# A change to a kernel

A Trainium2 kernel in Tile for eight cores. Each change is traced through the code before it is run; then its result is given, and at the end why.

## The inputs

From the reference program:

~~~python
kernel_name = 'mk_xattn_ffn_d1_seqx_r4_246e97'
~~~

The reference program's inputs, by name, type and shape, before any split over the cores:

~~~text
x: bfloat16 [2, 1024, 256]
ctx_1024: bfloat16 [2, 77, 256]
L0_xattn_Wq: bfloat16 [256, 256]
L0_xattn_bq: bfloat16 [256]
L0_xattn_Wk: bfloat16 [256, 256]
L0_xattn_bk: bfloat16 [256]
L0_ffn_Wr: bfloat16 [256, 8]
L0_ffn_W1: bfloat16 [8, 256, 1024]
L0_ffn_b1: bfloat16 [8, 1024]
L0_ffn_W2: bfloat16 [8, 1024, 256]
L0_ffn_b2: bfloat16 [8, 256]
~~~

## The kernel

This version passes the check below.

~~~python
from concourse import mybir
import concourse.bass as bass
from concourse.libnrt import PhysicalAddress, logical_to_physical_core_id
from concourse.replica_groups import get_dma_mask_from_physical
BF = mybir.dt.bfloat16
F32 = mybir.dt.float32
I16 = mybir.dt.int16
I32 = mybir.dt.int32
U32 = mybir.dt.uint32
PE_, ACT_, DVE_ = mybir.EngineType.PE, mybir.EngineType.Activation, mybir.EngineType.DVE
ALU = mybir.AluOpType
ACTF = mybir.ActivationFunctionType
AX = mybir.AxisListType
NC8 = ("core_a", "core_b", "hbm")
L = 77
C = 96
E = 8
def input_shard_spec():
    return {"x": (None, NC8, None)}
def kernel(tc, ins, outs):
    nc = tc.nc
    x, ctx = ins["x"], ins["ctx_1024"]
    Wq, bq, Wk, bk = (ins["L0_xattn_" + n] for n in ("Wq", "bq", "Wk", "bk"))
    Wr, W1, b1, W2, b2 = (ins["L0_ffn_" + n] for n in ("Wr", "W1", "b1", "W2", "b2"))
    out = outs[0]
    V, S, G, T = nc.vector, nc.scalar, nc.gpsimd, nc.tensor
    groups = [list(range(8))]
    with (
        tc.sbuf_pool(name="sb", bufs=1) as sb,
        tc.psum_pool(name="psy", bufs=1) as psy,
        tc.psum_pool(name="ps", bufs=6) as ps,
    ):
        cnt = [0]
        def sbt(shape, dt, name):
            return sb.tile(shape, dt, name=name)
        def pst(shape, dt=F32):
            cnt[0] += 1
            return ps.tile(shape, dt, tag="ps", name=f"ps{cnt[0]}")
        def scopy(o, i):
            S.activation(o, i, ACTF.Copy)
        ms = tc.manual_schedule()
        ms.__enter__()
        xt = sbt([128, 2, 256], BF, "xt")
        ct = sbt([L, 2, 256], BF, "ct")
        wq = sbt([128, 2, 256], BF, "wq")
        wk = sbt([128, 2, 256], BF, "wk")
        wr = sbt([128, 2, 8], BF, "wr")
        rqk = sbt([4, 128], BF, "rqk")
        rb1 = sbt([64, 128], BF, "rb1")
        b2r = sbt([8, 256], BF, "b2r")
        w1 = sbt([128, E, 2, 1024], BF, "w1")
        w2 = sbt([128, E, 8, 256], BF, "w2")
        nc.sync.dma_start(out=xt[:], in_=x.rearrange("b t d -> t b d"))
        nc.scalar.dma_start(out=wk[:], in_=Wk.rearrange("(k p) d -> p k d", p=128))
        nc.sync.dma_start(out=wq[:], in_=Wq.rearrange("(k p) d -> p k d", p=128))
        nc.scalar.dma_start(out=ct[:], in_=ctx.rearrange("b t d -> t b d"))
        nc.sync.dma_start(out=rqk[0:2, :], in_=bq.rearrange("(k p) -> k p", p=128))
        nc.scalar.dma_start(out=rqk[2:4, :], in_=bk.rearrange("(k p) -> k p", p=128))
        for e in range(E):
            nc.sync.dma_start(out=w1[:, e], in_=W1[e].rearrange("(k p) f -> p k f", p=128))
            nc.sync.dma_start(out=w2[:, e], in_=W2[e].rearrange("(k p) d -> p k d", p=128))
            if e == 1:
                nc.sync.dma_start(out=b2r[:], in_=b2[:, :])
        pid = nc.sync.partition_id()
        ident = sbt([128, 128], BF, "ident")
        ones = sbt([128, 128], BF, "ones")
        zeros = sbt([128, 128], BF, "zeros")
        pw = sbt([128, 2], F32, "pw")
        mean_w = sbt([128, 128], BF, "mean_w")
        eights = sbt([128, 128], BF, "eights")
        w8f = sbt([128, 8], F32, "w8f")
        w8r = sbt([1, 8], BF, "w8r")
        upper8 = sbt([128, 128], BF, "upper8")
        slot = sbt([128, E, C], I16, "slot")
        wrc = sbt([128, 2, 8], F32, "wrc")
        wrh = sbt([128, 2, 2, 9], BF, "wrh")
        V.memset(ones[:], 1.0)
        V.memset(zeros[:], 0.0)
        V.memset(pw[:], -0.5)
        V.memset(mean_w[:], 1.0 / 256)
        V.memset(eights[:], 8.0)
        V.memset(wrh[:, 0, :, 8:9], -1.0 / 256)
        V.memset(wrh[:, 1, :, 8:9], 0.0)
        G.affine_select(out=ident[:], in_=ones[:], compare_op=ALU.is_equal, fill=0.0,
                        base=0, pattern=[[-1, 128]], channel_multiplier=1)
        nc.gpsimd.dma_start(out=wr[:], in_=Wr.rearrange("(k p) e -> p k e", p=128))
        nc.gpsimd.dma_start(out=rb1[:], in_=b1.rearrange("e (k p) -> (e k) p", p=128))
        G.iota(w8f[:], pattern=[[-1, 8]], base=8, channel_multiplier=0,
               allow_small_or_imprecise_dtypes=True)
        G.tensor_copy(w8r[:], w8f[0:1, :])
        G.affine_select(out=upper8[:], in_=eights[:], compare_op=ALU.is_gt, fill=0.0,
                        base=0, pattern=[[1, 128]], channel_multiplier=-1)
        def warm(n):
            pw_ = pst([128, 64])
            for _ in range(n):
                T.matmul(pw_[:], ones[:], ones[:, 0:64], start=True, stop=True)
        fall = [sbt([128, 8, 256], BF, f"fall{b}") for b in range(2)]
        st = sbt([128, 2, 6], F32, "st")
        mv = sbt([128, 2, 2], F32, "mv")
        ve = sbt([128, 2], F32, "ve")
        r1 = sbt([128, 2], F32, "r1")
        xn = sbt([128, 2, 256], BF, "xn")
        xT = sbt([128, 2, 2, 128], BF, "xT")
        A = sbt([128, 2, 256], BF, "A")
        ctxT = sbt([128, 2, 2, L], BF, "ctxT")
        bqk = sbt([128, 4], BF, "bqk")
        b1c = sbt([128, 64], BF, "b1c")
        uv = sbt([128, 4], F32, "uv")
        vb = sbt([128, 2, 128], BF, "vb")
        M = sbt([128, 2, 2, L], BF, "M")
        xnT = sbt([128, 2, 2, 128], BF, "xnT")
        warm(36)
        for b in range(2):
            V.bn_stats(st[:, b], xt[:, b])
        for b in range(2):
            V.bn_aggr(mv[:, b], st[:, b])
        V.tensor_scalar(ve[:], mv[:, :, 1], 1e-5, None, ALU.add)
        G.tensor_tensor(r1[:], ve[:], pw[:], ALU.pow)
        px = pst([128, 2, 2, 128], BF)
        for b in range(2):
            for k in range(2):
                T.transpose(px[:, b, k, :], xt[:, b, k * 128:(k + 1) * 128], ident[:])
        scopy(xT[:], px[:])
        warm(10)
        pas = [None, None]
        for m in (1, 0):
            pas[m] = pst([128, 256])
            for k in range(2):
                T.matmul(pas[m][:], wk[:, k, m * 128:(m + 1) * 128], wq[:, k, :], start=(k == 0), stop=(k == 1))
        V.tensor_scalar(A[:, 1, :], pas[1][:], 1.0 / 32, None, ALU.mult)
        S.activation(A[:, 0, :], pas[0][:], ACTF.Copy, scale=1.0 / 32)
        pr = pst([128, 4], BF)
        T.transpose(pr[:], rqk[:], ident[:4, :4])
        pc = pst([128, 2, 2, L + 1], BF)
        for k in range(2):
            for b in range(2):
                T.transpose(pc[:, k, b, 0:L], ct[:, b, k * 128:(k + 1) * 128], ident[:L, :L])
        scopy(ctxT[:], pc[:, :, :, 0:L])
        pwr = pst([128, 8])
        for k in range(2):
            T.matmul(pwr[:], mean_w[:], wr[:, k, :], start=(k == 0), stop=(k == 1))
        V.tensor_copy(bqk[:], pr[:])
        puv = pst([128, 4])
        for m in range(2):
            for k in range(2):
                T.matmul(puv[:, m:m + 1], wk[:, k, m * 128:(m + 1) * 128], bqk[:, k:k + 1], start=(k == 0), stop=(k == 1))
        for m in range(2):
            for k in range(2):
                T.matmul(puv[:, 2 + m:3 + m], wq[:, k, m * 128:(m + 1) * 128], bqk[:, 2 + k:3 + k], start=(k == 0), stop=(k == 1))
        G.tensor_scalar(xn[:, 1], xt[:, 1], mv[:, 1, 0:1], r1[:, 1:2], ALU.subtract, ALU.mult)
        V.tensor_scalar(xn[:, 0], xt[:, 0], mv[:, 0, 0:1], r1[:, 0:1], ALU.subtract, ALU.mult)
        V.tensor_scalar(uv[:], puv[:], 1.0 / 32, None, ALU.mult)
        V.tensor_tensor(wrc[:], wr[:], pwr[:].unsqueeze(1).to_broadcast([128, 2, 8]), ALU.subtract)
        V.tensor_copy(wrh[:, 0, :, 0:8], wrc[:])
        V.tensor_tensor(wrh[:, 1, :, 0:8], wrc[:], wrh[:, 0, :, 0:8], ALU.subtract)
        G.tensor_copy(vb[:], uv[:, 0:2].unsqueeze(2).to_broadcast([128, 2, 128]))
        warm(4)
        pxn = pst([128, 2, 2, 128], BF)
        for k in range(2):
            T.transpose(pxn[:, 0, k, :], xn[:, 0, k * 128:(k + 1) * 128], ident[:])
        pm = pst([128, 2, 2, L])
        for m in range(2):
            for k in range(2):
                T.matmul(pm[:, m, :, :], A[:, k, m * 128:(m + 1) * 128], ctxT[:, k, :, :], start=(k == 0), stop=(k == 1))
        for k in range(2):
            T.transpose(pxn[:, 1, k, :], xn[:, 1, k * 128:(k + 1) * 128], ident[:])
        S.activation(M[:, 0], pm[:, 0], ACTF.Identity, bias=uv[:, 2:3])
        S.activation(M[:, 1], pm[:, 1], ACTF.Identity, bias=uv[:, 3:4])
        V.tensor_copy(xnT[:], pxn[:])
        G.iota(slot[:], pattern=[[-1, E], [8, C]], base=8, channel_multiplier=0)
        g = sbt([L, 2, 2, 9], BF, "g")
        pg = pst([L, 2, 9])
        for b in range(2):
            for i in range(4):
                k, h_ = i // 2, i % 2
                T.matmul(pg[:, b, :], ctxT[:, k, b, :], wrh[:, h_, k, :], start=(i == 0), stop=(i == 3))
        warm(6)
        psc = pst([128, 2, L])
        for b in range(2):
            for k in range(2):
                T.matmul(psc[:, b], xnT[:, b, k, :], M[:, k, b, :], start=(k == 0), stop=False)
            for k in range(2):
                T.matmul(psc[:, b], vb[:, k, :], ctxT[:, k, b, :], start=False, stop=(k == 1))
        nmx = sbt([128, 2], F32, "nmx")
        Pe = sbt([128, 2, L], F32, "Pe")
        P = sbt([128, 2, L], BF, "P")
        sm = sbt([128, 2], F32, "sm")
        rs = sbt([128, 2], F32, "rs")
        PT = sbt([L, 2, 128], BF, "PT")
        V.tensor_copy(g[:, 0], pg[:])
        V.tensor_reduce(nmx[:], psc[:], AX.X, ALU.max, negate=True)
        V.tensor_tensor(g[:, 1], pg[:], g[:, 0], ALU.subtract)
        for b in range(2):
            S.activation(Pe[:, b], psc[:, b], ACTF.Exp, bias=nmx[:, b:b + 1], accum_out=sm[:, b:b + 1])
        pys = [psy.tile([128, 256], F32, name=f"py{b}") for b in range(2)]
        for b in range(2):
            T.matmul(pys[b][:], ident[:], xt[:, b], start=True, stop=False, skip_group_check=True)
        plg = pst([128, 2, 9])
        T.matmul(plg[:], zeros[:], ones[:, 0:18], start=True, stop=False, skip_group_check=True)
        for b in range(2):
            for i in range(4):
                k, h_ = i // 2, i % 2
                T.matmul(plg[:, b], xT[:, b, k, :], wrh[:, h_, k, :], start=False, stop=False, skip_group_check=True)
        warm(18)
        V.reciprocal(rs[:], sm[:])
        V.tensor_tensor(P[:], Pe[:], rs[:].unsqueeze(2).to_broadcast([128, 2, L]), ALU.mult)
        ppt = pst([L, 2, 128], BF)
        for b in range(2):
            T.transpose(ppt[:, b], P[:, b], ident[:])
        V.tensor_copy(PT[:], ppt[:])
        warm(6)
        for b in range(2):
            for h_ in range(2):
                T.matmul(plg[:, b], PT[:, b], g[:, h_, b, :], start=False, stop=(h_ == 1), skip_group_check=True)
        for b in range(2):
            T.matmul(pys[b][:], PT[:, b], ct[:, b, :], start=False, stop=False, skip_group_check=True)
        warm(20)
        lm = sbt([128, 2], F32, "lm")
        ew = sbt([128, 2, 8], F32, "ew")
        code = sbt([128, 2], F32, "code")
        oh = sbt([128, 2, 8], BF, "oh")
        ohr = sbt([128, 2, 8], F32, "ohr")
        pos = sbt([128, 2], F32, "pos")
        nmu = sbt([128, 2], F32, "nmu")
        mu = sbt([128, 2], F32, "mu")
        nmr = sbt([128, 1], F32, "nmr")
        lg = sbt([128, 2, 8], F32, "lg")
        sq = sbt([128, 256], F32, "sq")
        ssq = sbt([128, 2], F32, "ssq")
        ve2 = sbt([128, 2], F32, "ve2")
        r2 = sbt([128, 2], F32, "r2")
        h = sbt([128, 2, 256], BF, "h")
        nb2 = sbt([128, 2], F32, "nb2")
        el = sbt([128, 2, 8], F32, "el")
        pe = sbt([128, 2], F32, "pe")
        pmx = sbt([128, 2], F32, "pmx")
        ohg = sbt([128, 2, 8], BF, "ohg")
        Sm = sbt([128, 2, E, C], BF, "Sm")
        Sg = sbt([128, 2, E, C], BF, "Sg")
        V.tensor_copy(nmu[:], plg[:, :, 8])
        V.tensor_reduce(lm[:], plg[:, :, 0:8], AX.X, ALU.max)
        for b in range(2):
            S.activation(sq[:], pys[b][:], ACTF.Square, bias=nmu[:, b:b + 1], accum_out=ssq[:, b:b + 1])
        for b in range(2):
            V.scalar_tensor_tensor(ew[:, b], plg[:, b, 0:8], lm[:, b:b + 1], w8f[:], ALU.is_equal, ALU.mult)
        V.tensor_reduce(code[:], ew[:], AX.X, ALU.max)
        V.tensor_tensor(oh[:], w8f[:].unsqueeze(1).to_broadcast([128, 2, 8]),
                        code[:].unsqueeze(2).to_broadcast([128, 2, 8]), ALU.is_equal)
        V.tensor_scalar(mu[:], nmu[:], -1.0, None, ALU.mult)
        V.tensor_copy(lg[:], plg[:, :, 0:8])
        V.tensor_scalar(ve2[:], ssq[:], 1.0 / 256, 1e-5, ALU.mult, ALU.add)
        G.tensor_tensor(r2[:], ve2[:], pw[:], ALU.pow)
        prk = pst([128, 2, 8])
        T.matmul(prk[:], zeros[:], ones[:, 0:16], start=True, stop=False, skip_group_check=True)
        for b in range(2):
            T.matmul(prk[:, b], ones[0:1, :], w8r[:], start=False, stop=False, skip_group_check=True)
        T.matmul(prk[:, 1], eights[:], oh[:, 0], start=False, stop=False, skip_group_check=True)
        for b in range(2):
            T.matmul(prk[:, b], upper8[:], oh[:, b], start=False, stop=True, skip_group_check=True)
        warm(16)
        prb = pst([128, 64], BF)
        T.transpose(prb[:], rb1[:], ident[:64, :64])
        pcnt = pst([128, 8])
        for b in range(2):
            T.matmul(pcnt[:], ones[:], oh[:, b], start=(b == 0), stop=(b == 1))
        warm(24)
        for b in range(2):
            V.tensor_tensor_reduce(ohr[:, b], oh[:, b], prk[:, b], 1.0, 0.0, ALU.mult, ALU.add, pos[:, b:b + 1])
        for b in range(2):
            V.tensor_scalar(Sm[:, b], slot[:], pos[:, b:b + 1], None, ALU.is_equal)
        V.tensor_tensor(nmr[:], nmu[:, 1:2], r2[:, 1:2], ALU.mult)
        S.activation(h[:, 1], pys[1][:], ACTF.Identity, bias=nmr[:], scale=r2[:, 1:2])
        V.tensor_scalar(h[:, 0], pys[0][:], mu[:, 0:1], r2[:, 0:1], ALU.subtract, ALU.mult)
        V.scalar_tensor_tensor(nb2[:], lm[:], -1.0, r2[:], ALU.mult, ALU.mult)
        for b in range(2):
            S.activation(el[:, b], lg[:, b], ACTF.Exp, bias=nb2[:, b:b + 1], scale=r2[:, b:b + 1],
                         accum_out=pe[:, b:b + 1])
        V.tensor_copy(b1c[:], prb[:])
        hs = sbt([128, 2, E, C], BF, "hs")
        pds = {}
        for hf in range(2):
            for k in range(2):
                pd = pst([128, 4, C])
                pds[hf, k] = pd
                for b in range(2):
                    T.matmul(pd[:], h[:, b, k * 128:(k + 1) * 128], Sm[:, b, hf * 4:hf * 4 + 4, :],
                             start=(b == 0), stop=(b == 1))
        for k in range(2):
            V.tensor_copy(hs[:, k, 0:4, :], pds[0, k][:])
        STs = sbt([C, E, 2, 128], BF, "STs")
        ohT = sbt([8, 2, 128], BF, "ohT")
        def build_st(j):
            pt_ = pst([C, 2, 2, 128], BF)
            for i in range(2):
                for b in range(2):
                    T.transpose(pt_[:, i, b, :], Sg[:, b, 2 * j + i, :], ident[:])
            V.tensor_copy(STs[:, 2 * j:2 * j + 2], pt_[:])
        def b2_prep():
            po_ = pst([8, 2, 128], BF)
            for b in range(2):
                T.transpose(po_[:, b, :], ohg[:, b], ident[:])
            V.tensor_copy(ohT[:], po_[:])
        def b2_term():
            for b in range(2):
                T.matmul(pys[b][:], ohT[:, b, :], b2r[:], start=False, stop=False, skip_group_check=True)
        gls = {}
        osb = {}
        def mm1(e):
            gl = sb.tile([128, 8, C], BF, tag="gl", bufs=3, name=f"gl{e}")
            gls[e] = gl
            for hf in range(2):
                p1 = pst([128, 4, C])
                for j in range(4):
                    ft = hf * 4 + j
                    for k in range(2):
                        T.matmul(p1[:, j], w1[:, e, k, ft * 128:(ft + 1) * 128], hs[:, k, e, :],
                                 start=(k == 0), stop=(k == 1))
                z = sb.tile([128, 4, C], BF, tag="z", bufs=4, name=f"z{e}{hf}")
                V.tensor_tensor(z[:], p1[:], b1c[:, e * 8 + hf * 4:e * 8 + hf * 4 + 4].unsqueeze(2).to_broadcast([128, 4, C]), ALU.add)
                S.activation(gl[:, hf * 4:hf * 4 + 4], z[:], ACTF.Gelu)
        def mm2(e):
            p2 = pst([C, 256])
            for ft in range(8):
                T.matmul(p2[:], gls[e][:, ft], w2[:, e, ft, :], start=(ft == 0), stop=(ft == 7))
            o = sb.tile([C, 256], BF, tag="o", bufs=4, name=f"o{e}")
            osb[e] = o
            scopy(o[:], p2[:])
        def comb(e):
            for b in range(2):
                T.matmul(pys[b][:], STs[:, e, b, :], osb[e][:], start=False, stop=(e == E - 1),
                         skip_group_check=True)
        key = sbt([128, 8], F32, "key")
        m8 = sbt([128, 8], F32, "m8")
        i8 = sbt([128, 8], U32, "i8")
        ef = sbt([128, 2], F32, "ef")
        kB = sbt([128, 1], F32, "kB")
        sel = sbt([128, 1], F32, "sel")
        dif = sbt([128, 1], F32, "dif")
        ovd = sbt([128, 2], F32, "ovd")
        ovi = sbt([128, 2], I32, "ovi")
        ovn = sbt([128, 2], I32, "ovn")
        mm1(0)
        V.scalar_tensor_tensor(key[:], pcnt[:], 8.0, w8f[:], ALU.mult, ALU.add)
        V.reciprocal(pmx[:], pe[:])
        for k in range(2):
            V.tensor_copy(hs[:, k, 4:8, :], pds[1, k][:])
        mm1(1)
        for b in range(2):
            V.tensor_scalar(ohg[:, b], oh[:, b], pmx[:, b:b + 1], None, ALU.mult)
            V.tensor_scalar(Sg[:, b], slot[:], pos[:, b:b + 1], pmx[:, b:b + 1], ALU.is_equal, ALU.mult)
        V.max(m8[:], key[:])
        V.max_index(i8[:], m8[:], key[:])
        V.tensor_copy(ef[:], i8[:, 0:2])
        V.tensor_scalar(kB[:], m8[:, 0:1], float(8 * C), None, ALU.subtract)
        V.tensor_tensor(sel[:], kB[:], m8[:, 1:2], ALU.is_gt)
        V.tensor_scalar(ovd[:], ef[:], float(8 * C), None, ALU.subtract)
        V.scalar_tensor_tensor(dif[:], ovd[:, 0:1], float(8 * C), ovd[:, 1:2], ALU.subtract, ALU.subtract)
        V.scalar_tensor_tensor(ovd[:, 1:2], dif[:], sel[:, 0:1], ovd[:, 1:2], ALU.mult, ALU.add)
        V.tensor_tensor(dif[:], ef[:, 0:1], ef[:, 1:2], ALU.subtract)
        V.tensor_copy(ovi[:, 0:1], i8[:, 0:1])
        V.scalar_tensor_tensor(ovi[:, 1:2], dif[:], sel[:, 0:1], ef[:, 1:2], ALU.mult, ALU.add)
        V.tensor_copy(ovn[:, 0:1], m8[:, 0:1])
        V.tensor_tensor(ovn[:, 1:2], kB[:], m8[:, 1:2], ALU.max)
        mm2(0)
        mm1(2)
        mm2(1)
        build_st(0)
        mm1(3)
        b2_prep()
        mm2(2)
        comb(0)
        for e in range(3, E):
            if e + 1 < E:
                mm1(e + 1)
            if e < 6:
                build_st(e - 2)
            if e == 5:
                b2_term()
            mm2(e)
            comb(e - 2)
        comb(E - 2)
        comb(E - 1)
        def overflow(w):
            e = nc.values_load(ovi[0:1, w:w + 1], engines=[PE_, DVE_], min_val=0, max_val=E - 1,
                               skip_runtime_bounds_check_because="an index from max_index over 8 experts")
            pw_ = sb.tile([128, 2], F32, name=f"ov_pos{w}")
            V.tensor_scalar(pw_[:], pos[:], ovd[:, w:w + 1], None, ALU.add)
            s2 = sb.tile([128, 2, C], BF, name=f"ov_s{w}")
            g2 = sb.tile([128, 2, C], BF, name=f"ov_g{w}")
            for b in range(2):
                V.tensor_scalar(s2[:, b], slot[:, 0], pw_[:, b:b + 1], None, ALU.is_equal)
                V.tensor_scalar(g2[:, b], slot[:, 0], pw_[:, b:b + 1], pmx[:, b:b + 1], ALU.is_equal, ALU.mult)
            b1e = sb.tile([128, 8], BF, name=f"ov_b{w}")
            V.tensor_copy(b1e[:], b1c[:].rearrange("p (e f) -> p e f", e=E)[:, bass.ds(e, 1), :].rearrange("p o f -> p (o f)"))
            pd = pst([128, 2, C])
            for k in range(2):
                for b in range(2):
                    T.matmul(pd[:, k], h[:, b, k * 128:(k + 1) * 128], s2[:, b], start=(b == 0), stop=(b == 1))
            hs2 = sb.tile([128, 2, C], BF, name=f"ov_h{w}")
            V.tensor_copy(hs2[:], pd[:])
            pt_ = pst([C, 2, 128], BF)
            for b in range(2):
                T.transpose(pt_[:, b, :], g2[:, b], ident[:])
            st2 = sb.tile([C, 2, 128], BF, name=f"ov_st{w}")
            V.tensor_copy(st2[:], pt_[:])
            gl2 = sb.tile([128, 8, C], BF, name=f"ov_gl{w}")
            z2 = sb.tile([128, 8, C], BF, name=f"ov_z{w}")
            for hf in range(2):
                p1 = pst([128, 4, C])
                for j in range(4):
                    ft = hf * 4 + j
                    for k in range(2):
                        T.matmul(p1[:, j], w1[:, bass.ds(e, 1), k, ft * 128:(ft + 1) * 128].rearrange("p o f -> p (o f)"),
                                 hs2[:, k], start=(k == 0), stop=(k == 1))
                V.tensor_tensor(z2[:, hf * 4:hf * 4 + 4], p1[:],
                                b1e[:, hf * 4:hf * 4 + 4].unsqueeze(2).to_broadcast([128, 4, C]), ALU.add)
                S.activation(gl2[:, hf * 4:hf * 4 + 4], z2[:, hf * 4:hf * 4 + 4], ACTF.Gelu)
            p2 = pst([C, 256])
            for ft in range(8):
                T.matmul(p2[:], gl2[:, ft], w2[:, bass.ds(e, 1), ft, :].rearrange("p o f -> p (o f)"),
                         start=(ft == 0), stop=(ft == 7))
            o2 = sb.tile([C, 256], BF, name=f"ov_o{w}")
            V.tensor_copy(o2[:], p2[:])
            for b in range(2):
                T.matmul(pys[b][:], st2[:, b, :], o2[:], start=False, stop=True, skip_group_check=True)
        why = "a token count"
        n0 = nc.values_load(ovn[0:1, 0:1], engines=[PE_, ACT_, DVE_], min_val=0, max_val=4095,
                            skip_runtime_bounds_check_because=why)
        with tc.If(n0 > 8 * C + 8):
            overflow(0)
            n1 = nc.values_load(ovn[0:1, 1:2], engines=[PE_, ACT_, DVE_], min_val=0, max_val=4095,
                                skip_runtime_bounds_check_because=why)
            with tc.If(n1 > 8 * C + 8):
                overflow(1)
        fins = [sbt([128, 256], BF, f"fin{b}") for b in range(2)]
        V.tensor_copy(fins[0][:], pys[0][:])
        scopy(fins[1][:], pys[1][:])
        ms.__exit__(None, None, None)
        pieces = [(b, slice(q * 64, q * 64 + 64)) for b in range(2) for q in range(2)]
        with tc.collective(replica_groups=groups, shared_outs=[f[:] for f in fall], sems=4) as cc:
            for arm in tc.SwitchCoreId([mybir.EngineType.Pool], n=128):
                rank = arm.logical % 8
                phys = [logical_to_physical_core_id(arm.logical - rank + r, arm.node_id_4) for r in range(8)]
                root = PhysicalAddress.from_phys(phys[0], node_id=arm.pa.node_id)
                for i, (b, q) in enumerate(pieces):
                    cc.remote_dma(
                        fall[b][q, rank], fins[b][q, :], remote_sem=cc.sems[i], pid=root.pnc, routing_id=root.rid,
                        dma_engine_mask=get_dma_mask_from_physical(arm.pa.phys, root.phys))
                if rank == 0:
                    total = sum(get_dma_mask_from_physical(p, root.phys).bit_count() for p in phys)
                    for i, (b, q) in enumerate(pieces):
                        cc.wait_inc(cc.sems[i], total, acquire=[fall[b][q]])
        with tc.If(pid == 0):
            for b, q in pieces:
                nc.sync.dma_start(out=out[b].rearrange("(r t) d -> t r d", t=128)[q], in_=fall[b][q])
~~~

## The check

Each version is built for the chip and then run in the instruction-level simulator with its race detector on. The run must end, and the outputs must be finite and agree with the reference within bounds. A version can fail by a data race, a semaphore race, a deadlock, NaN or inf, wrong values, a read of memory that it has not written, or a refusal by the build. The simulator fills memory that was never written with NaN and refuses most reads of bytes that still belong to an earlier tile. Tile gives a tile its slot at its first write; tiles of one tag take their slots in the order in which the code first writes them, while other ready work may be reordered; a deadlock over slots is found when the kernel is built.

## Change 1, to the kernel above

~~~diff
--- before.py
+++ after.py
@@ -276,6 +276,34 @@
             S.activation(el[:, b], lg[:, b], ACTF.Exp, bias=nb2[:, b:b + 1], scale=r2[:, b:b + 1],
                          accum_out=pe[:, b:b + 1])
         V.tensor_copy(b1c[:], prb[:])
+        key = sbt([128, 8], F32, "key")
+        m8 = sbt([128, 8], F32, "m8")
+        i8 = sbt([128, 8], U32, "i8")
+        ef = sbt([128, 2], F32, "ef")
+        kB = sbt([128, 1], F32, "kB")
+        sel = sbt([128, 1], F32, "sel")
+        dif = sbt([128, 1], F32, "dif")
+        d2 = sbt([128, 1], F32, "d2")
+        mB = sbt([128, 1], F32, "mB")
+        ovd = sbt([128, 2], F32, "ovd")
+        ovi = sbt([128, 2], I32, "ovi")
+        ovn = sbt([128, 2], I32, "ovn")
+        V.scalar_tensor_tensor(key[:], pcnt[:], 8.0, w8f[:], ALU.mult, ALU.add)
+        V.max(m8[:], key[:])
+        V.max_index(i8[:], m8[:], key[:])
+        G.tensor_copy(ef[:], i8[:, 0:2])
+        V.tensor_scalar(kB[:], m8[:, 0:1], float(8 * C), None, ALU.subtract)
+        V.tensor_tensor(sel[:], kB[:], m8[:, 1:2], ALU.is_gt)
+        V.tensor_tensor(mB[:], kB[:], m8[:, 1:2], ALU.max)
+        G.tensor_scalar(ovd[:], ef[:], float(8 * C), None, ALU.subtract)
+        G.tensor_tensor(dif[:], ef[:, 0:1], ef[:, 1:2], ALU.subtract)
+        G.tensor_scalar(d2[:], dif[:], float(8 * C), sel[:, 0:1], ALU.subtract, ALU.mult)
+        G.tensor_scalar(dif[:], dif[:], sel[:, 0:1], None, ALU.mult)
+        G.tensor_tensor(ovd[:, 1:2], ovd[:, 1:2], d2[:], ALU.add)
+        G.tensor_tensor(ef[:, 1:2], ef[:, 1:2], dif[:], ALU.add)
+        G.tensor_copy(ovi[:], ef[:])
+        G.tensor_copy(ovn[:, 0:1], m8[:, 0:1])
+        G.tensor_copy(ovn[:, 1:2], mB[:])
         hs = sbt([128, 2, E, C], BF, "hs")
         pds = {}
         for hf in range(2):
@@ -329,18 +357,7 @@
             for b in range(2):
                 T.matmul(pys[b][:], STs[:, e, b, :], osb[e][:], start=False, stop=(e == E - 1),
                          skip_group_check=True)
-        key = sbt([128, 8], F32, "key")
-        m8 = sbt([128, 8], F32, "m8")
-        i8 = sbt([128, 8], U32, "i8")
-        ef = sbt([128, 2], F32, "ef")
-        kB = sbt([128, 1], F32, "kB")
-        sel = sbt([128, 1], F32, "sel")
-        dif = sbt([128, 1], F32, "dif")
-        ovd = sbt([128, 2], F32, "ovd")
-        ovi = sbt([128, 2], I32, "ovi")
-        ovn = sbt([128, 2], I32, "ovn")
         mm1(0)
-        V.scalar_tensor_tensor(key[:], pcnt[:], 8.0, w8f[:], ALU.mult, ALU.add)
         V.reciprocal(pmx[:], pe[:])
         for k in range(2):
             V.tensor_copy(hs[:, k, 4:8, :], pds[1, k][:])
@@ -348,19 +365,6 @@
         for b in range(2):
             V.tensor_scalar(ohg[:, b], oh[:, b], pmx[:, b:b + 1], None, ALU.mult)
             V.tensor_scalar(Sg[:, b], slot[:], pos[:, b:b + 1], pmx[:, b:b + 1], ALU.is_equal, ALU.mult)
-        V.max(m8[:], key[:])
-        V.max_index(i8[:], m8[:], key[:])
-        V.tensor_copy(ef[:], i8[:, 0:2])
-        V.tensor_scalar(kB[:], m8[:, 0:1], float(8 * C), None, ALU.subtract)
-        V.tensor_tensor(sel[:], kB[:], m8[:, 1:2], ALU.is_gt)
-        V.tensor_scalar(ovd[:], ef[:], float(8 * C), None, ALU.subtract)
-        V.scalar_tensor_tensor(dif[:], ovd[:, 0:1], float(8 * C), ovd[:, 1:2], ALU.subtract, ALU.subtract)
-        V.scalar_tensor_tensor(ovd[:, 1:2], dif[:], sel[:, 0:1], ovd[:, 1:2], ALU.mult, ALU.add)
-        V.tensor_tensor(dif[:], ef[:, 0:1], ef[:, 1:2], ALU.subtract)
-        V.tensor_copy(ovi[:, 0:1], i8[:, 0:1])
-        V.scalar_tensor_tensor(ovi[:, 1:2], dif[:], sel[:, 0:1], ef[:, 1:2], ALU.mult, ALU.add)
-        V.tensor_copy(ovn[:, 0:1], m8[:, 0:1])
-        V.tensor_tensor(ovn[:, 1:2], kB[:], m8[:, 1:2], ALU.max)
         mm2(0)
         mm1(2)
         mm2(1)
@@ -376,10 +380,15 @@
                 build_st(e - 2)
             if e == 5:
                 b2_term()
-            mm2(e)
+            if e + 1 < E:
+                mm2(e)
             comb(e - 2)
-        comb(E - 2)
-        comb(E - 1)
+        p2 = pst([C, 256])
+        for ft in range(8):
+            T.matmul(p2[:], gls[E - 1][:, ft], w2[:, E - 1, ft, :], start=(ft == 0), stop=(ft == 7))
+            if ft == 3:
+                comb(E - 2)
+        ov_ps = [pst([128, 2, C]), pst([C, 2, 128], BF), pst([128, 4, C]), pst([128, 4, C]), pst([C, 256])]
         def overflow(w):
             e = nc.values_load(ovi[0:1, w:w + 1], engines=[PE_, DVE_], min_val=0, max_val=E - 1,
                                skip_runtime_bounds_check_because="an index from max_index over 8 experts")
@@ -392,13 +401,13 @@
                 V.tensor_scalar(g2[:, b], slot[:, 0], pw_[:, b:b + 1], pmx[:, b:b + 1], ALU.is_equal, ALU.mult)
             b1e = sb.tile([128, 8], BF, name=f"ov_b{w}")
             V.tensor_copy(b1e[:], b1c[:].rearrange("p (e f) -> p e f", e=E)[:, bass.ds(e, 1), :].rearrange("p o f -> p (o f)"))
-            pd = pst([128, 2, C])
+            pd = ov_ps[0]
             for k in range(2):
                 for b in range(2):
                     T.matmul(pd[:, k], h[:, b, k * 128:(k + 1) * 128], s2[:, b], start=(b == 0), stop=(b == 1))
             hs2 = sb.tile([128, 2, C], BF, name=f"ov_h{w}")
             V.tensor_copy(hs2[:], pd[:])
-            pt_ = pst([C, 2, 128], BF)
+            pt_ = ov_ps[1]
             for b in range(2):
                 T.transpose(pt_[:, b, :], g2[:, b], ident[:])
             st2 = sb.tile([C, 2, 128], BF, name=f"ov_st{w}")
@@ -406,7 +415,7 @@
             gl2 = sb.tile([128, 8, C], BF, name=f"ov_gl{w}")
             z2 = sb.tile([128, 8, C], BF, name=f"ov_z{w}")
             for hf in range(2):
-                p1 = pst([128, 4, C])
+                p1 = ov_ps[2 + hf]
                 for j in range(4):
                     ft = hf * 4 + j
                     for k in range(2):
@@ -415,7 +424,7 @@
                 V.tensor_tensor(z2[:, hf * 4:hf * 4 + 4], p1[:],
                                 b1e[:, hf * 4:hf * 4 + 4].unsqueeze(2).to_broadcast([128, 4, C]), ALU.add)
                 S.activation(gl2[:, hf * 4:hf * 4 + 4], z2[:, hf * 4:hf * 4 + 4], ACTF.Gelu)
-            p2 = pst([C, 256])
+            p2 = ov_ps[4]
             for ft in range(8):
                 T.matmul(p2[:], gl2[:, ft], w2[:, bass.ds(e, 1), ft, :].rearrange("p o f -> p (o f)"),
                          start=(ft == 0), stop=(ft == 7))
@@ -432,6 +441,9 @@
                                 skip_runtime_bounds_check_because=why)
             with tc.If(n1 > 8 * C + 8):
                 overflow(1)
+        osb[E - 1] = sbt([C, 256], BF, "o_last")
+        scopy(osb[E - 1][:], p2[:])
+        comb(E - 1)
         fins = [sbt([128, 256], BF, f"fin{b}") for b in range(2)]
         V.tensor_copy(fins[0][:], pys[0][:])
         scopy(fins[1][:], pys[1][:])
~~~

### Trace

1. The diff, hunk by hunk:
   - Hunk 1 moves the overflow bookkeeping above the `hs` tile. It adds `d2` and `mB` ([128,1] F32) and puts most small operations on `G`. `key` still reads PSUM tile `pcnt`.
   - Hunks 2 and 3 delete the old tile declarations, the old `key` line and the old chain.
   - Hunk 4 skips `mm2(7)`, writes expert 7's second product inline into an outer `p2`, puts `comb(6)` after `ft == 3`, and names five PSUM tiles `ov_ps`.
   - Hunks 5 to 8 make `overflow` use those five tiles, tag `ps`, bufs 6.
   - Hunk 9 copies `p2` to `o_last` and runs `comb(7)` after the conditional.

2. Does the rewritten arithmetic give the same selector values? The old chain had `dif = (ovd0 - 768) - ovd1`, with ovd0 = ef0 - 768 and ovd1 = ef1 - 768, so dif = ef0 - ef1 - 768. Then ovd1 gained dif times sel.
   - The new code takes `dif = ef0 - ef1`, and `d2 = (dif - 768) * sel`, added to ovd1. This is the same value.
   - `ovd` is formed from `ef` before `ef[:, 1:2]` changes, and the change comes later: `G.tensor_tensor(ef[:, 1:2], ef[:, 1:2], dif[:], ALU.add)`. So ovd1 uses the old ef1.
   - `d2` reads `dif` before the in-place `dif * sel`.
   - `ovi` is then copied from `ef`: index 0 unchanged, index 1 equal to ef1 + (ef0 - ef1)·sel, as before. These are integers from 0 to 7, exact in fp32.
   - `ovn` takes m8[0] and max(kB, m8[1]) through `mB`, as before. The values match.

3. Are the operands legal on GpSimd? The Trainium skill says GpSimd cannot touch PSUM. The only PSUM operand in the chain is `pcnt`, and its reader is `V.scalar_tensor_tensor(key[:], pcnt[:], ...)`, with `w8f` in SBUF, so one PSUM input.
   - Every `G` operand (`i8`, `ef`, `ovd`, `dif`, `sel`, `d2`, `mB`, `m8`, `ovi`, `ovn`) is SBUF. Both `V.max` and `V.max_index` stay on Vector.
   - The mixed immediate and [128,1] scalar in `d2` have types F32 and F32. The U32 to F32 and F32 to I32 copies are ordinary casts of small integers. No operand breaks a stated rule.

4. Is the chain ordered on GpSimd? The Trainium skill warns that consecutive Pool instructions do not form a barrier between the Q7 cores, which matters when one core reads partitions that another wrote. Each operation here covers all 128 partitions and reads each partition's own values, so core k reads only partitions 16k to 16k+15. Besides, dependencies on `dif`, `ef` and `ovd` go through tiles, and Tile emits the waits. Cross-engine edges such as `i8` and `m8` (V to G), `sel` and `mB` (V to G), `ovd` (G to V) and `ovi`, `ovn` (G to the loading engines) are tile accesses too.

5. Is every moved read written first? `pcnt` is finished by `T.matmul(pcnt[:], ones[:], oh[:, b], start=(b == 0), stop=(b == 1))`, before hunk 1. `w8f` is written by the first iota. `pmx` is still written by `V.reciprocal` after `mm1(0)`, and none of the moved lines reads it. `key` has 8 columns for `V.max`. Reading `pcnt` earlier also frees its slot before the four `pds` tiles, which lightens the pressure there.

6. The tail of the expert loop. Trip e=3: `mm1(4)`, `build_st(1)`, `mm2(3)`, `comb(1)`. Trip e=5: `mm1(6)`, `build_st(3)` (experts 6 and 7), `b2_term`, `mm2(5)`, `comb(3)`. Trip e=7: no `mm1`, no `mm2`, `comb(5)`.
   - After the loop, four matmuls into `p2`, then `comb(6)`, then four more. `osb[6]` came from trip 6. `gls[7]` came from `mm1(7)` in trip 6; with 3 bufs, gl7 follows gl4, last read by `mm2(4)`.
   - Does `comb(6)` break the open `p2` group? It writes `pys[0]` and `pys[1]`, which are other banks of pool `psy`. The clear by `start` covers only its own bank, so `p2`'s partial sum stays.

7. The slots. PSUM: 2 banks for `psy` plus 6 for `ps`, 8 in all. `p2` remains live until `scopy(osb[E - 1][:], p2[:])` after the conditional. Can the overflow block starve? Its first writes run `ov_ps[0]`, `[1]`, `[2]`, `[3]`, `[4]`: five slots plus `p2` is six. Earlier `ps` tiles (such as the `p2` of expert 6, or the last `p1`) have their readers, `scopy` or `V.tensor_tensor`, before the conditional, and none of those readers waits on the overflow. Even with slots taken in rotation, five tiles after `p2` do not come round to its slot. The first-write order equals the list order.

8. `overflow(1)` uses the same five tiles again rather than new ones, so it needs no sixth slot. `pd` of the second pass is overwritten only after `V.tensor_copy(hs2[:], pd[:])` of the first, an access on the same tile that Tile tracks; likewise for `pt_`, both `p1` and `p2`. Each restarts with `start` on its first matmul (or a transpose), so stale sums do not add in. The inner `p1[:, j]` groups run one after another, so clearing bits for j=1 does not disturb the finished j=0.
   - The tiles are first written in the outer branch, and last used in the nested one. How releases are placed across nested branches is not printed; no later `ps` tile asks for a slot, so nothing waits on such a release.

9. Name capture: `p2 = ov_ps[4]` inside `overflow` is local, as in `mm2`; the outer `p2` stays expert 7's tile. `e` and `ft` are also local in the function.

10. When the branch is not taken, the `ov_ps` tiles are never read outside it. After it, `o_last` is written whole from `p2` ([96,256]), and `comb(7)` adds with `start=False`. If the branch runs, its additions into `pys` with `stop=True` come before `comb(7)`; the Trainium skill says last_mm has no observable effect, and `skip_group_check=True` stands on both. The final copies to `fins` follow `comb(7)`. Only the fp32 order of the sum changes.

11. Weighing: the riskiest new access is `scopy(osb[E - 1][:], p2[:])` after a conditional that writes five tiles of the same tag. It is closed by `ov_ps = [...]`, which limits both overflow passes to five slots beside `p2`. What remains is the build's treatment of tiles written first inside a branch and used in a nested one, which the printed lines do not show failing. The forecast is a pass.

Verdict before the run: it passes the check (chance of passing: 81 in 100).

### Result

The version passed the check.

## Why change 1 passed

A near version deadlocked:

~~~text
concourse.bass_interp.DeadlockException: Deadlock detected!
Tile ps59_907 (needed by I-892, BassTileConditionalBlock from kernel.py::437) is waiting for a slot of tag 'ps' of pool 'ps' (bufs=6); only 1 of that tag's slots is held (by ps58_876), but this control-flow block can't start until as many are free as its body uses.
If the tiles on a line above must be live at the same time, raise bufs= for their tag or give some of them another tag.
Core 0, ins I-1026, InstActivation from kernel.py::40 deadlocked waiting for instruction I-892, BassTileConditionalBlock from kernel.py::437 to start in instruction I-1026
[cut]
~~~

From that version to this one:

~~~diff
--- before.py
+++ after.py
@@ -389,4 +389,5 @@
             if ft == 3:
                 comb(E - 2)
+        ov_ps = [pst([128, 2, C]), pst([C, 2, 128], BF), pst([128, 4, C]), pst([128, 4, C]), pst([C, 256])]
         def overflow(w):
             e = nc.values_load(ovi[0:1, w:w + 1], engines=[PE_, DVE_], min_val=0, max_val=E - 1,
@@ -401,5 +402,5 @@
             b1e = sb.tile([128, 8], BF, name=f"ov_b{w}")
             V.tensor_copy(b1e[:], b1c[:].rearrange("p (e f) -> p e f", e=E)[:, bass.ds(e, 1), :].rearrange("p o f -> p (o f)"))
-            pd = pst([128, 2, C])
+            pd = ov_ps[0]
             for k in range(2):
                 for b in range(2):
@@ -407,5 +408,5 @@
             hs2 = sb.tile([128, 2, C], BF, name=f"ov_h{w}")
             V.tensor_copy(hs2[:], pd[:])
-            pt_ = pst([C, 2, 128], BF)
+            pt_ = ov_ps[1]
             for b in range(2):
                 T.transpose(pt_[:, b, :], g2[:, b], ident[:])
@@ -415,5 +416,5 @@
             z2 = sb.tile([128, 8, C], BF, name=f"ov_z{w}")
             for hf in range(2):
-                p1 = pst([128, 4, C])
+                p1 = ov_ps[2 + hf]
                 for j in range(4):
                     ft = hf * 4 + j
@@ -424,5 +425,5 @@
                                 b1e[:, hf * 4:hf * 4 + 4].unsqueeze(2).to_broadcast([128, 4, C]), ALU.add)
                 S.activation(gl2[:, hf * 4:hf * 4 + 4], z2[:, hf * 4:hf * 4 + 4], ACTF.Gelu)
-            p2 = pst([C, 256])
+            p2 = ov_ps[4]
             for ft in range(8):
                 T.matmul(p2[:], gl2[:, ft], w2[:, bass.ds(e, 1), ft, :].rearrange("p o f -> p (o f)"),
~~~

The place most easily broken is the expert-7 sum `p2`. It is written before the conditional and read only after it, by `scopy(osb[E - 1][:], p2[:])`, so it keeps one of the six `ps` slots while the block waits to start.

The rule comes from the message: a "control-flow block can't start until as many are free as its body uses".

In the near version `overflow` called `pst` for `pd`, `pt_`, two `p1` and `p2`, and it is traced twice. That makes ten tiles of tag `ps` in the body of the outer `If`. The message shows "only 1 of that tag's slots is held (by ps58_876)", and counted in code order the 58th `pst` call is the outer `p2`, so five were free and the block still could not start. The kernel before the change has the same ten tiles in its `If`, holds no `ps` tile across it, and passes. So the ten can share six slots in turn, and the block asks for all six, one more than were free. The activation I-1026, from the line inside `scopy`, waits for the block to start, and the first such call after the block is the read of `p2`. The slot that this read would free is therefore never released.

`ov_ps = [pst([128, 2, C]), ...]` makes five tiles once, and both passes take them by index. The body then needs five slots beside the one held, exactly six. The second pass rewrites each tile after the first pass's reader, an order Tile tracks on the tile.

On a chip. No chip run of this version is shown, and a pass in the simulator leaves that open.

The trace in hindsight. The forecast was right. Step 7 decided it: five `ov_ps` tiles plus `p2` make six, the size of the pool; step 8 adds that the second pass takes no new tile. Tested against the code, one step is false in a detail: step 1 counts nine hunks, but the diff has eight. Hunks 5 to 7 change `overflow`, and hunk 8 adds `o_last` and `comb(7)`. Nothing later rests on that count. The arithmetic of step 2, the trips of step 6 and the five-slot count hold on recounting. Step 7 looked for starvation among tiles and did not state that the block claims its slots before it starts; the message supplies that. The result settles the doubt in steps 8 and 11 about tiles first written in a branch and used in a nested one: the build accepts them. Those two steps rested on unprinted builder behaviour and said so.

To carry over. When a pool tile stays live across a conditional and is read only after it, count the slots of its tag that the whole body uses, nested branches included: those slots plus the held tiles must fit in bufs. Ten fresh tiles that shared slots in turn claimed all six here, while five reused tiles claimed five.
